# A change to a kernel

A Trainium2 kernel in raw Bass. Each change is traced through the code before it is run; then its result is given, and at the end why.

## The kernel

This version passes the check below. Parts that the changes do not touch are left out, as marked.

~~~python
import concourse.bass as bass
from concourse import mybir
from contextlib import ExitStack
class At:
    def __init__(self, i, c):
        self.i, self.c = i, c
    def lin(self, k, c0=0):
        c = k * self.c + c0
        return c if isinstance(self.i, int) else self.i * (2 * k) + c
    def half(self, k, back, c0=0):
        c = k * ((self.c - back) // 2) + c0
        return c if isinstance(self.i, int) else self.i * k + c
def adaln_kernel(nc, x, A, B, C, gamma, beta, wf, uf, bf, wi, ui, bi, wc, uc, bc, wo, uo, bo, in_c, cond, wmod, out):
    f32 = mybir.dt.float32
    f32r = mybir.dt.float32r
    i32 = mybir.dt.int32
    ALU = mybir.AluOpType
    ACT = mybir.ActivationFunctionType
    AX = mybir.AxisListType
    P = 128
    NB, S, D = x.shape
    K = P // NB
    L = S // K
    H = D // P
    SKIP = 8
    PAIRS = L // 2
    SP0 = SKIP // 2
    RP1 = PAIRS - SP0
    W = 2 * D
    GROUP = 8
    NG = PAIRS // GROUP
    GC = 2 * GROUP * K
    EPS = 1e-5
    TOL = 2.0 ** -18
    G0 = GROUP + 3
    O0 = G0 + GROUP
    UNITS2 = O0 + PAIRS + 2
    TAIL = G0 + PAIRS
    CS = G0 - 1
    C0W = 8
    R1LAG = 6
    UNITS1 = PAIRS + 4
    LATE = ["wf", "wi", "wc", "uf", "ui", "uc", "wo", "uo"]
    LOADS = {1: ["B", "A", "wmod", "C"], 2: ["affine"], 3: ["wf"], 4: ["wi"], 5: ["wc"], 6: ["bias"]}
    RAW = 8
    x_v = x.rearrange("b (k t) d -> (b k) (t d)", k=K)
    out_v = out.rearrange("b (k t) d -> (b k) (t d)", k=K)
    wmod_v = wmod.rearrange("(k p) n -> p k n", p=P)
    h_park = nc.dram_tensor("h_park", [PAIRS, P, W], f32, kind="Internal").ap()
    ctx = ExitStack()
    with ctx:
        def sb(name, shape, dt=f32):
            return ctx.enter_context(nc.sbuf_tensor(name, shape, dt))
        def sem(name):
            return ctx.enter_context(nc.semaphore(name))
        ident = sb("ident", [P, P])
        ones = sb("ones", [P, 1])
        mhalf = sb("mhalf", [P, 2])
        epst = sb("epst", [P, 2])
        AT = sb("AT", [P, H, D])
        uoT = sb("uoT", [P, H, D])
        SPLIT = ["C", "wf", "wi", "wc", "uf", "ui", "uc", "wo"]
        whi = {n: sb(n + "T_hi", [P, H, D], f32r) for n in SPLIT}
        wlo = {n: sb(n + "T_lo", [P, H, D], f32r) for n in SPLIT}
        gag = sb("gag", [P, D])
        gab = sb("gab", [P, D])
        cb1 = sb("cb1", [P, D])
        sbt = sb("sbt", [P, D])
        gbT = sb("gbT", [P, H, NB])
        bias = sb("bias", [P, 4, H])
        bias0 = sb("bias0", [P, 3, H])
        c0 = sb("c0", [P, H])
        c0hi = sb("c0hi", [P, H], f32r)
        c0lo = sb("c0lo", [P, H], f32r)
        state = sb("state", [P, PAIRS * W])
        hi = sb("hi", [P, 2, H, NB, GC], f32r)
        lo = sb("lo", [P, 2, H, NB, GC], f32r)
        xin = sb("xin", [P, 2, W])
        htok = sb("htok", [P, 2, W])
        h2tok = sb("h2tok", [P, W])
        y = sb("y", [P, W])[:, :]
        ow = sb("ow", [P, W])[:, :]
        pre = sb("pre", [P, D])
        hs = sb("hs", [P, 2, H, P])
        hs_hi = sb("hs_hi", [P, 2, H, P], f32r)
        hs_lo = sb("hs_lo", [P, 2, H, P], f32r)
        h_skip = sb("h_skip", [P, D])
        h_end = sb("h_end", [P, D])
        gf = sb("gf", [P, H, GC])
        gi = sb("gi", [P, H, GC])
        gg = sb("gg", [P, H, GC])
        cst = sb("cst", [P, H, GC])
        chi = sb("chi", [P, H, GC], f32r)
        clo = sb("clo", [P, H, GC], f32r)
        uvec = sb("uvec", [P, H, GC])
        whi["B"], wlo["B"] = chi, clo
        ca1, sa = uvec[:, 0, :], uvec[:, 1, :]
        hmT_hi, hmT_lo = (r[:, 0, 0, 0:4, :].rearrange("p (i c) n -> p i (c n)", i=2) for r in (hi, lo))
        st = sb("st", [P, 2, 6])
        stb = sb("stb", [P, 2, 6])
        mv = sb("mv", [P, 2, 2])
        mvb = sb("mvb", [P, 2, 2])
        ve = sb("ve", [P, 2])
        rstd = sb("rstd", [P, 2])
        rstdb = sb("rstdb", [P, 2])
        cnt = sb("cnt", [P, 1])
        miss = sb("miss", [1, 1])
        again = sb("again", [1, 1], i32)
        EARLY = ["B", "A", "C"]
        NAMES = EARLY + LATE
        at = RAW * W
        raw = {n: state[:, at + i * W:at + (i + 1) * W].rearrange("p (m d) -> p m d", m=H) for i, n in enumerate(EARLY)}
        at += len(EARLY) * W
        for i, n in enumerate(LATE):
            raw[n] = (gf, gi, gg)[i % 3][:, :, :]
        wm = [state[:, at + 2 * j * W:at + 2 * (j + 1) * W].rearrange("p (k n) -> p k n", k=H) for j in range(3)]
        at += 6 * W
        gamma_b = state[:, at:at + D]
        beta_b = state[:, at + D:at + 2 * D]
        cn = state[0:NB, at + W:at + W + D]
        csig = state[0:NB, at + W + D:at + 2 * W]
        at += 2 * W
        scT = state[:, at:at + H * NB].rearrange("p (k b) -> p k b", k=H)
        scE = state[:, at + D:at + D + H * P].rearrange("p (k b n) -> p k b n", k=H, b=NB)
        at += W
        ga = state[:, at:at + D]
        gmag = state[:, at + D:at + 2 * D]
        gs = state[:, at + 2 * D:at + 2 * D + H * NB].rearrange("p (k b) -> p k b", k=H)
        gm = state[:, at + 3 * D:at + 3 * D + H * NB].rearrange("p (k b) -> p k b", k=H)
        def bank(name):
            return ctx.enter_context(nc.psum_tensor(name, [P, 512], f32))
        psR, psC, psT, psF, psI, psG, psW, psO = (bank(n) for n in (
            "psR", "psC", "psT", "psF", "psI", "psG", "psW", "psO"))
        BANK = dict(zip(NAMES, (psI, psG, psI, psG, psO, psI, psG, psO, psI, psG, psO)))
        def place(name):
            before = [i for i in range(NAMES.index(name)) if BANK[NAMES[i]] is BANK[name]]
            last = before[-1] if before else None
            return last, sum(n in whi for n in NAMES[:last + 1]) if before else 0
        def nth_split(name):
            return sum(n in whi for n in NAMES[:NAMES.index(name)])
        def whole(name):
            if name == "B":
                return state[:, 0:W].rearrange("p (k d) -> p k d", k=H)
            if name == "C":
                return ow.rearrange("p (k d) -> p k d", k=H)
            return (cst, uvec)[LATE.index(name) % 2][:, :, :]
        def ow_of(u):
            return ow if u < TAIL else (y, h2tok[:, :], ow)[(u - TAIL) % 3]
        def psW_of(u):
            return psW if u < TAIL else (psF, psG, psW)[(u - TAIL) % 3]
        def psO_of(u):
            return psO if u < TAIL else (psI, psO)[(u - TAIL) % 2]
        def back_of(u):
            back = 1 if u <= TAIL else 2
            return back if has(u, O0 + back, PAIRS) and u != TAIL + 1 else None
        q_ident = sem("q_ident")
        q_table = sem("q_table")
        q_w = {n: sem("q_w_" + n) for n in NAMES}
        q_wm = [sem(f"q_wm{j}") for j in range(3)]
        q_cond = sem("q_cond")
        q_affine = sem("q_affine")
        q_bias = sem("q_bias")
        q_wT = sem("q_wT")
        q_whi = sem("q_whi")
        q_wcopy = sem("q_wcopy")
        q_wlo = sem("q_wlo")
        q_sig = sem("q_sig")
        q_silu = sem("q_silu")
        q_scTp = sem("q_scTp")
        q_scT = sem("q_scT")
        q_mod = sem("q_mod")
        q_tab = sem("q_tab")
        q_tables = sem("q_tables")
        q_uc0 = sem("q_uc0")
        q_bias0 = sem("q_bias0")
        a_x = [sem(f"a_xin{i}") for i in range(2)]
        a_stats = sem("a_stats")
        a_mv = sem("a_mv")
        a_ve = sem("a_ve")
        a_rstd = sem("a_rstd")
        a_tmp = sem("a_tmp")
        a_h = sem("a_h")
        a_park = [sem(f"a_park{i}") for i in range(2)]
        a_T = sem("a_T")
        a_hT = sem("a_hT")
        a_hl = sem("a_hl")
        a_sc = sem("a_sc")
        a_B = sem("a_B")
        a_xb = sem("a_xb")
        a_r = sem("a_r")
        a_pre = sem("a_pre")
        a_tanh = sem("a_tanh")
        a_end = sem("a_end")
        s_x = [sem(f"s_xin{i}") for i in range(2)]
        s_h = [sem(f"s_hin{i}") for i in range(2)]
        s_r = sem("s_r")
        s_pre = sem("s_pre")
        s_tanh = sem("s_tanh")
        s_hsh = sem("s_hsh")
        s_hsl = sem("s_hsl")
        s_skip = sem("s_skip")
        s_C = sem("s_C")
        s_y = sem("s_y")
        s_stA = sem("s_stA")
        s_mvA = sem("s_mvA")
        s_veA = sem("s_veA")
        s_rA = sem("s_rA")
        s_tmpA = sem("s_tmpA")
        s_xg = sem("s_xg")
        s_x1 = sem("s_x1")
        s_stB = sem("s_stB")
        s_mvB = sem("s_mvB")
        s_veB = sem("s_veB")
        s_rB = sem("s_rB")
        s_tmpB = sem("s_tmpB")
        s_scB = sem("s_scB")
        s_h2 = sem("s_h2")
        s_T = sem("s_T")
        s_hi = sem("s_hi")
        s_lo = sem("s_lo")
        s_gate = sem("s_gate")
        s_f = sem("s_f")
        s_i = sem("s_i")
        s_g = sem("s_g")
        s_fc = sem("s_fc")
        s_ig = sem("s_ig")
        s_c = sem("s_c")
        s_chi = sem("s_chi")
        s_clo = sem("s_clo")
        s_U = sem("s_U")
        s_u = sem("s_u")
        s_W = sem("s_W")
        s_ws = sem("s_ws")
        s_ot = sem("s_ot")
        s_ob = sem("s_ob")
        s_TO = sem("s_TO")
        s_fin = sem("s_fin")
        s_out = sem("s_out")
        k_diff = sem("k_diff")
        k_sum = sem("k_sum")
        k_flag = sem("k_flag")
        s_apart = sem("s_apart")
        of_start = [*q_w.values(), *q_wm, q_cond, q_affine, q_bias, q_wT, q_whi, q_wcopy, q_wlo, q_sig, q_silu, q_scTp,
                    q_scT, q_mod, q_tab, q_tables, q_uc0, q_bias0, *a_x, a_stats, a_mv, a_ve, a_rstd, a_tmp, a_h, *a_park, a_T, a_hT,
                    a_hl, a_sc, a_B, a_xb, a_r, a_pre, a_tanh, a_end]
        of_middle = [*s_x, *s_h, s_r, s_pre, s_tanh, s_hsh, s_hsl, s_skip, s_C, s_y, s_stA, s_mvA, s_veA, s_rA, s_tmpA,
                     s_xg, s_x1, s_stB, s_mvB, s_veB, s_rB, s_tmpB, s_scB, s_h2, s_T, s_hi, s_lo, s_gate, s_f, s_i, s_g,
                     s_fc, s_ig, s_c, s_chi, s_clo, k_diff, k_sum]
        of_end = [s_U, s_u, s_W, s_ws, s_ot, s_ob, s_TO, s_fin, s_out, k_flag, s_apart]
        r_over = sem("r_over")
        r_next = sem("r_next")
        def ranges(cuts, end):
            return list(zip(cuts, cuts[1:] + [end]))
        RUNS1 = ranges([*range(max(LOADS) + 2), RP1, RP1 + 1, RP1 + 2, RP1 + 3, RP1 + 4, RP1 + 5, RP1 + 6], UNITS1)
        cuts = {*range(G0 + 1), PAIRS, PAIRS + 1, PAIRS + 2, PAIRS + 3, O0 + 1, O0 + 2, *range(TAIL, UNITS2)}
        for g in range(NG + 1):
            cuts |= {G0 + GROUP * g, G0 + GROUP * g + 1, G0 + GROUP * g - 1}
        RUNS2 = ranges(sorted(c for c in cuts if c < UNITS2), UNITS2)
        def walk(eng, runs, unit):
            for a, b in runs:
                n = (b - a) // 2
                if n < 2:
                    n = 0
                if n:
                    with eng.Fori(0, n) as i:
                        unit(At(i, a), a)
                        unit(At(i, a + 1), a + 1)
                for c in range(a + 2 * n, b):
                    unit(At(0, c), c)
        def pair1(v, ref, back):
            return v.lin(1, SP0 - back) if ref - back < RP1 else v.lin(1, -RP1 - back)
        def has(ref, first, n):
            return first <= ref < first + n
        def grp(ref):
            return (ref - G0) // GROUP
        def pos(ref):
            return (ref - G0) % GROUP
        def row(p, off=0, n=W):
            return state[:, bass.ds(p * W + off, n)]
        def tposed(m):
            return psT[:, m * 2 * P:(m + 1) * 2 * P].rearrange("p (t b k) -> p t b k", t=2, b=NB)
        def ring(buf, v, ref, back, m):
            g, p = (ref - back) // GROUP, v.lin(1, -back - GROUP * ((ref - back) // GROUP))
            part = buf[:, g % 2, m, :, bass.ds(p * (2 * K), 2 * K)]
            return part.rearrange("p b (t k) -> p t b k", t=2)
        def apart(eng):
            eng.sem_inc(s_apart, 1)
        def rounds(eng, body, name):
            left = eng.alloc_register("rounds_" + name)
            eng.reg_mov(left, K)
            with eng.Fori(0, left) as r:
                body()
                eng.wait_ge(k_flag, 1)
                eng.reg_mov(left, eng.value_load(again[0:1, 0:1], min_val=0, max_val=K))
                eng.drain().then_inc(r_over, 1)
                eng.wait_ge(r_next, r + 1)
        block = ctx.enter_context(nc.Block())
        @block.sync
        def _(sp):
            weights = dict(zip(("A", "B", "C", "wf", "wi", "wc", "uf", "ui", "uc", "wo", "uo"),
                               (A, B, C, wf, wi, wc, uf, ui, uc, wo, uo)))
            def load(what):
                if what == "wmod":
                    for j in (1, 2):
                        sp.dma_start(wm[j], wmod_v[:, :, j * W:(j + 1) * W]).then_inc(q_wm[j], 16)
                elif what == "affine":
                    for dst, src in ((gamma_b, gamma), (beta_b, beta)):
                        sp.dma_start(dst, src.rearrange("(o n) -> o n", o=1).broadcast_to([P, D])).then_inc(q_affine, 16)
                elif what == "bias":
                    for j, src in enumerate((bf, bi, bc, bo)):
                        sp.dma_start(bias[:, j, :], src.rearrange("(m p) -> p m", p=P),
                                     allow_slow_non_contiguous=True).then_inc(q_bias, 16)
                    sp.dma_start(c0[:, :], in_c.rearrange("(m p) -> p m", p=P),
                                 allow_slow_non_contiguous=True).then_inc(q_bias, 16)
                else:
                    sp.dma_start(raw[what], weights[what].rearrange("(m p) d -> p m d", p=P)).then_inc(q_w[what], 16)
            def unit1(v, ref):
                if has(ref, 0, PAIRS):
                    if ref >= 2:
                        sp.wait_ge(a_tmp, v.lin(2, -2))
                    p = pair1(v, ref, 0)
                    sp.dma_start(xin[:, ref % 2, :], x_v[:, bass.ds(p * W, W)]).then_inc(a_x[ref % 2], 16)
                if has(ref, 2, PAIRS):
                    sp.wait_ge(a_h, v.lin(2, -2))
                    p = pair1(v, ref, 2)
                    sp.dma_start(h_park[bass.ds(p, 1), :, :].rearrange("o p w -> p (o w)"),
                                 htok[:, ref % 2, :]).then_inc(a_park[ref % 2], 16)
                for what in LOADS.get(ref, []):
                    load(what)
            def clear(sems):
                for s in sems:
                    sp.sem_clear(s)
            def unit2(v, ref):
                if has(ref, 0, PAIRS):
                    if ref >= 2:
                        sp.wait_ge(s_x1, v.lin(2, -2))
                    sp.dma_start(xin[:, ref % 2, :], x_v[:, bass.ds(v.lin(W), W)]).then_inc(s_x[ref % 2], 16)
                    sp.dma_start(htok[:, ref % 2, :],
                                 h_park[bass.ds(v.lin(1), 1), :, :].rearrange("o p w -> p (o w)")).then_inc(s_h[ref % 2], 16)
                if 1 <= ref < len(LATE) - 2:
                    sp.wait_ge(q_wT, len(EARLY) + ref)
                    load(LATE[ref + 2])
                back = back_of(ref)
                if back:
                    sp.wait_ge(s_fin, v.lin(1, 1 - O0 - back))
                    sp.dma_start(out_v[:, bass.ds(v.lin(W, -(O0 + back) * W), W)],
                                 row(v.lin(1, -O0 - back))).then_inc(s_out, 16)
                if ref == TAIL:
                    clear(of_start)
                if ref == TAIL + 4:
                    clear(of_middle)
            left = sp.alloc_register("rounds_sp")
            sp.reg_mov(left, K)
            with sp.Fori(0, left) as r:
                sp.dma_start(cn, cond).then_inc(q_cond, 16)
                sp.dma_start(wm[0], wmod_v[:, :, 0:W]).then_inc(q_wm[0], 16)
                walk(sp, RUNS1, unit1)
                sp.wait_ge(a_park[0], 16 * (PAIRS // 2))
                sp.wait_ge(a_park[1], 16 * (PAIRS // 2))
                sp.wait_ge(a_T, PAIRS)
                walk(sp, RUNS2, unit2)
                sp.wait_ge(s_out, 16 * PAIRS)
                sp.wait_ge(k_flag, 1)
                sp.reg_mov(left, sp.value_load(again[0:1, 0:1], min_val=0, max_val=K))
                sp.wait_ge(r_over, r * 4 + 4)
                apart(sp)
                clear(of_end)
                sp.sem_inc(r_next, 1)
        @block.gpsimd
        def _(pool):
            pool.memset(ident[:, :], 0.0).then_inc(q_ident, 1)
            pool.wait_ge(q_ident, 1)
            pool.affine_select(out=ident[:, :], in_=ident[:, :], compare_op=ALU.not_equal, fill=1.0, base=0,
                               pattern=[[-1, P]], channel_multiplier=1).then_inc(q_ident, 1)
            pool.memset(mhalf[:, :], -0.5).then_inc(q_ident, 1)
            pool.memset(ones[:, :], 1.0).then_inc(q_ident, 1)
            pool.memset(epst[:, :], EPS).then_inc(q_ident, 1)
            pool.memset(h_skip[:, :], 0.0).then_inc(q_ident, 1)
            pool.wait_ge(q_ident, 6)
            def weight(name):
                if name in whi:
                    pool.wait_ge(q_wcopy, nth_split(name) + 1)
                    pool.wait_ge(q_whi, NAMES.index(name) + 1)
                    pool.tensor_tensor(wlo[name][:, :, :], whole(name), whi[name][:, :, :].bitcast(f32),
                                       ALU.subtract).then_inc(q_wlo, 1)
            def unit1(v, ref):
                if has(ref, 1, PAIRS):
                    pool.wait_ge(a_mv, v.lin(2))
                    pool.tensor_tensor(ve[:, :], mv[:, :, 1], epst[:, :], ALU.add).then_inc(a_ve, 1)
                    pool.wait_ge(a_ve, v.lin(1))
                    pool.tensor_tensor(rstd[:, :], ve[:, :], mhalf[:, :], ALU.pow).then_inc(a_rstd, 1)
                    if ref == 1:
                        pool.wait_ge(q_tab, 2)
                    for tt in range(2):
                        pool.wait_ge(a_sc, v.lin(2, tt - 1))
                        h = htok[:, (ref - 1) % 2, tt * D:(tt + 1) * D]
                        pool.tensor_tensor(h, h, sa, ALU.add).then_inc(a_h, 1)
                if ref in (1, 4):
                    weight({1: "B", 4: "C"}[ref])
            def state_low(v, tt):
                pool.wait_ge(s_hsh, v.lin(2, -2 * CS + tt + 1))
                pool.tensor_tensor(hs_lo[:, tt, :, :], hs[:, tt, :, :], hs_hi[:, tt, :, :].bitcast(f32),
                                   ALU.subtract).then_inc(s_hsl, 1)
            def unit2(v, ref):
                if has(ref, 3, PAIRS):
                    pool.wait_ge(s_scB, v.lin(2, -4))
                    h2 = h2tok[:, :].rearrange("p (t d) -> p t d", t=2)
                    pool.tensor_tensor(h2, h2, sbt[:, :].rearrange("p (o d) -> p o d", o=1).broadcast_to([P, 2, D]),
                                       ALU.add).then_inc(s_h2, 1)
                if has(ref, G0 + 1, PAIRS):
                    pool.wait_ge(s_i, v.lin(2, -2 * G0))
                    pool.wait_ge(s_g, v.lin(2, -2 * G0))
                    pool.tensor_tensor(gi[:, :, :], gi[:, :, :], gg[:, :, :], ALU.mult).then_inc(s_ig, 1)
                if has(ref, CS, PAIRS - CS):
                    state_low(v, 0)
                if has(ref, 1, PAIRS):
                    pool.wait_ge(s_x[(ref - 1) % 2], v.half(16, 1, 16))
                    xg = xin[:, (ref - 1) % 2, :].rearrange("p (t d) -> p t d", t=2)
                    pool.tensor_tensor(xg, xg, gab[:, :].rearrange("p (o d) -> p o d", o=1).broadcast_to([P, 2, D]),
                                       ALU.add).then_inc(s_xg, 1)
                if has(ref, 2, PAIRS):
                    pool.wait_ge(s_mvB, v.lin(2, -2))
                    if ref >= 3:
                        pool.wait_ge(s_rA, v.lin(1, -1))
                    pool.tensor_tensor(ve[:, :], mvb[:, :, 1], epst[:, :], ALU.add).then_inc(s_veB, 1)
                    pool.wait_ge(s_veB, v.lin(1, -1))
                    pool.tensor_tensor(rstdb[:, :], ve[:, :], mhalf[:, :], ALU.pow).then_inc(s_rB, 1)
                if has(ref, 1, PAIRS):
                    pool.wait_ge(s_mvA, v.lin(2))
                    if ref >= 2:
                        pool.wait_ge(s_rB, v.lin(1, -1))
                    pool.tensor_tensor(ve[:, :], mv[:, :, 1], epst[:, :], ALU.add).then_inc(s_veA, 1)
                    pool.wait_ge(s_veA, v.lin(1))
                    pool.tensor_tensor(rstd[:, :], ve[:, :], mhalf[:, :], ALU.pow).then_inc(s_rA, 1)
                if has(ref, CS, PAIRS - CS):
                    state_low(v, 1)
                if 1 <= ref <= len(LATE):
                    weight(LATE[ref - 1])
                if has(ref, O0, PAIRS):
                    pool.wait_ge(s_ot, v.lin(1, -O0 + 1))
                    for m in range(H):
                        o4 = ow_of(ref)[:, m * GC:(m + 1) * GC].rearrange("p (t b k) -> p t b k", t=2, b=NB)
                        g4 = gbT[:, m:m + 1, :].rearrange("p o (b k) -> p o b k", k=1).broadcast_to([P, 2, NB, K])
                        pool.tensor_tensor(o4, o4, g4, ALU.mult).then_inc(s_ob, 1)
            def body():
                walk(pool, RUNS1, unit1)
                pool.wait_ge(q_tab, 16)
                walk(pool, RUNS2, unit2)
            rounds(pool, body, "pool")
        @block.scalar
        def _(act):
            act.wait_ge(q_ident, 6)
            act.activation(cnt[:, :], ones[:, :], ACT.Sigmoid).then_inc(q_table, 1)
            act.wait_ge(q_table, 1)
            def weight(name):
                act.wait_ge(q_wT, NAMES.index(name) + 1)
                if name in whi:
                    if name in LATE[2:]:
                        act.wait_ge(q_wlo, LATE.index(name) + 1)
                    act.activation(whole(name), BANK[name][:, :].rearrange("p (k d) -> p k d", k=H),
                                   ACT.Copy).then_inc(q_wcopy, 1)
                dst = {"A": AT, "uo": uoT}.get(name)
                dst = whi[name] if dst is None else dst
                act.activation(dst[:, :, :], BANK[name][:, :].rearrange("p (k d) -> p k d", k=H), ACT.Copy).then_inc(q_whi, 1)
            def prepare():
                act.wait_ge(q_cond, 16)
                act.activation(csig, cn, ACT.Sigmoid).then_inc(q_sig, 1)
                weight("B")
                weight("A")
            def tanhs(sem_in, sem_out, v, tt, back, apart):
                if not apart:
                    act.wait_ge(sem_in, v.lin(4, -4 * back + 2 * tt + H))
                    act.activation(hs[:, tt, :, :], pre[:, :].rearrange("p (m n) -> p m n", m=H), ACT.Tanh).then_inc(sem_out, H)
                    return
                for m in range(H):
                    act.wait_ge(sem_in, v.lin(4, -4 * back + 2 * tt + m + 1))
                    act.activation(hs[:, tt, m, :], pre[:, m * P:(m + 1) * P], ACT.Tanh).then_inc(sem_out, 1)
            def unit1(v, ref):
                rec = has(ref, R1LAG, RP1)
                if rec:
                    tanhs(a_pre, a_tanh, v, 0, R1LAG, True)
                if has(ref, 3, PAIRS):
                    act.wait_ge(a_T, v.lin(1, -2))
                    if ref >= 5:
                        act.wait_ge(a_B, v.lin(1, -4))
                    b = (ref - 3) % 2
                    act.activation(hmT_hi[:, b, :], (psT, psC)[b][:, :], ACT.Copy).then_inc(a_hT, 1)
                if rec:
                    tanhs(a_pre, a_tanh, v, 1, R1LAG, True)
                if has(ref, 4, PAIRS):
                    act.wait_ge(a_B, v.lin(1, -3))
                    act.activation(row(pair1(v, ref, 4)), (psW, psO)[ref % 2][:, :], ACT.Copy).then_inc(a_xb, 1)
                if has(ref, 1, PAIRS):
                    act.wait_ge(a_rstd, v.lin(1))
                    for tt in range(2):
                        act.wait_ge(a_tmp, v.lin(2, tt - 1))
                        h = htok[:, (ref - 1) % 2, tt * D:(tt + 1) * D]
                        act.activation(h, h, ACT.Copy, scale=rstd[:, tt:tt + 1]).then_inc(a_sc, 1)
                if ref == 3:
                    weight("C")
            def state_of(v, ref, tt):
                if ref > CS:
                    act.wait_ge(s_hsl, v.lin(2, -2 * CS + tt - 1))
                if ref < G0:
                    for m in range(H):
                        act.wait_ge(s_r, v.lin(4, 2 * tt + m + 1))
                        act.activation(hs[:, tt, m, :], (psR, psF)[m][:, 0:P], ACT.Tanh).then_inc(s_tanh, 1)
                else:
                    tanhs(s_pre, s_tanh, v, tt, G0, False)
                if ref >= CS:
                    act.wait_ge(s_tanh, v.lin(4, 2 * tt + 2))
                    if ref > CS:
                        act.wait_ge(s_C, v.lin(1))
                    act.activation(hs_hi[:, tt, :, :], hs[:, tt, :, :], ACT.Copy).then_inc(s_hsh, 1)
            def unit2(v, ref):
                if 1 <= ref <= len(LATE):
                    weight(LATE[ref - 1])
                if has(ref, 0, PAIRS):
                    state_of(v, ref, 0)
                if has(ref, G0 + 1, PAIRS) and pos(ref - 1) < GROUP - 1:
                    act.wait_ge(s_c, v.lin(1, -G0))
                    act.activation(chi[:, :, :], cst[:, :, :], ACT.Copy).then_inc(s_chi, 1)
                if has(ref, 3, PAIRS):
                    act.wait_ge(s_T, v.lin(1, -2))
                    for m in range(H):
                        act.activation(ring(hi, v, ref, 3, m), tposed(m), ACT.Copy).then_inc(s_hi, 1)
                if has(ref, 0, PAIRS):
                    state_of(v, ref, 1)
                if has(ref, O0, PAIRS) and pos(ref) == 0:
                    act.wait_ge(s_U, (ref - O0) // GROUP + 1)
                    if ref > O0:
                        act.wait_ge(s_ws, 2 * (ref - O0))
                    for m in range(H):
                        act.activation(uvec[:, m, :], psC[:, m * GC:(m + 1) * GC], ACT.Identity,
                                       bias=bias[:, 3, m:m + 1]).then_inc(s_u, 1)
                if has(ref, 2, PAIRS):
                    act.wait_ge(s_rB, v.lin(1, -1))
                    for tt in range(2):
                        act.wait_ge(s_tmpB, v.lin(2, tt - 3))
                        h2 = h2tok[:, tt * D:(tt + 1) * D]
                        act.activation(h2, h2, ACT.Copy, scale=rstdb[:, tt:tt + 1]).then_inc(s_scB, 1)
                if has(ref, O0, PAIRS):
                    act.wait_ge(s_ws, v.lin(2, -2 * O0 + 2))
                    act.activation(ow_of(ref), ow_of(ref), ACT.Tanh).then_inc(s_ot, 1)
                if has(ref, G0, PAIRS):
                    if ref > G0:
                        act.wait_ge(s_c, v.lin(1, -G0))
                    for n, (dst, src, fn, s) in enumerate(((gf, psF, ACT.Sigmoid, s_f), (gi, psI, ACT.Sigmoid, s_i),
                                                           (gg, psG, ACT.Tanh, s_g))):
                        act.wait_ge(s_gate, v.lin(3, -3 * G0 + n + 1))
                        if ref == G0 and n == 0:
                            act.wait_ge(q_bias0, 1)
                        with_bias = bias0 if pos(ref) == 0 else bias
                        for m in range(H):
                            act.activation(dst[:, m, :], src[:, m * GC:(m + 1) * GC], fn,
                                           bias=with_bias[:, n, m:m + 1]).then_inc(s, 1)
            def body():
                prepare()
                walk(act, RUNS1, unit1)
                act.wait_ge(q_bias, 16 * 5)
                walk(act, RUNS2, unit2)
            rounds(act, body, "act")
        @block.vector
        def _(dve):
            dve.wait_ge(q_ident, 6)
            n_tab = [0]
            def halfw(t, tt):
                return t[:, tt * D:(tt + 1) * D]
            def tab(ins):
                n_tab[0] += 1
                ins.then_inc(q_tab, 1)
            def tabs_done():
                dve.wait_ge(q_tab, n_tab[0])
# ... lines 574 to 587 left out
            def tables():
                dve.wait_ge(q_mod, 4)
                tab(dve.tensor_copy(sbt[:, :], psO[:, D:W]))
                tab(dve.tensor_scalar(cb1[:, :], psF[:, 0:D], 1.0, None, ALU.add))
                gbp = psR[:, D:D + H * NB].rearrange("p (k b) -> p k b", k=H)
                for src, up, down in ((psO[:, 0:D], ga, gmag), (gbp, gs, gm)):
                    tab(dve.tensor_scalar(up, src, 0.25, None, ALU.max))
                    tab(dve.tensor_scalar(down, src, -0.25, None, ALU.min))
            def more_tables():
# ... lines 597 to 609 left out
            def initial():
                dve.wait_ge(q_bias, 16 * 5)
                tab(dve.tensor_copy(c0hi[:, :], c0[:, :]))
                tabs_done()
                dve.tensor_tensor(c0lo[:, :], c0[:, :], c0hi[:, :].bitcast(f32), ALU.subtract).then_inc(q_tables, 1)
            def adds(sem_in, sem_out, v, tt, back, p, apart):
                if not apart:
                    dve.wait_ge(sem_in, v.lin(4, -4 * back + 2 * tt + H))
                    xb = row(p).rearrange("p (m t n) -> p m t n", m=H, t=2)[:, :, tt, :]
                    dve.tensor_tensor(pre[:, :].rearrange("p (m n) -> p m n", m=H),
                                      psR[:, 0:D].rearrange("p (m n) -> p m n", m=H), xb, ALU.add).then_inc(sem_out, H)
                    return
                for m in range(H):
                    dve.wait_ge(sem_in, v.lin(4, -4 * back + 2 * tt + m + 1))
                    xb = row(p, m * 2 * P + tt * P, P)
                    dve.tensor_tensor(pre[:, m * P:(m + 1) * P], (psR, psF)[m][:, 0:P], xb, ALU.add).then_inc(sem_out, 1)
            def unit1(v, ref):
                rec, norm = has(ref, R1LAG, RP1), has(ref, 1, PAIRS)
                src, dst = xin[:, (ref - 1) % 2, :], htok[:, (ref - 1) % 2, :]
                def count(tt):
                    if has(ref, 1, PAIRS - 1):
                        if tt == 0:
                            dve.wait_ge(a_x[ref % 2], v.half(16, 0, 16))
                            dve.wait_ge(a_mv, v.lin(2))
                            apart(dve)
                        dve.bn_stats(st[:, tt, :], halfw(xin[:, ref % 2, :], tt)).then_inc(a_stats, 1)
# ... lines 636 to 638 left out
                if norm:
# ... lines 640 to 650 left out
                    for tt in range(2):
                        dve.wait_ge(a_mv, v.lin(2, tt - 1))
                        dve.scalar_tensor_tensor(halfw(dst, tt), halfw(src, tt), mv[:, tt, 0:1], ca1,
                                                 ALU.subtract, ALU.mult).then_inc(a_tmp, 1)
                if rec:
                    adds(a_r, a_pre, v, 1, R1LAG, v.lin(1, SP0 - R1LAG), True)
# ... lines 657 to 782 left out
            def body():
                n_tab[0] = 0
                prepare()
                dve.tensor_copy(hs[:, 1, :, :], h_skip[:, :].rearrange("p (m n) -> p m n", m=H)).then_inc(a_end, 1)
                walk(dve, RUNS1, unit1)
                dve.wait_ge(a_tanh, 4 * RP1)
                dve.tensor_copy(h_end[:, :].rearrange("p (m n) -> p m n", m=H), hs[:, 1, :, :]).then_inc(a_end, 1)
                dve.wait_ge(a_end, 2)
# ... lines 791 to 797 left out
        def _(pe):
            pe.wait_ge(q_ident, 6)
            def table(j, ps):
                pe.wait_ge(q_wm[j], 16)
                for k in range(H):
                    last = pe.matmul(ps[:, :], scE[:, k, :, :].rearrange("p b n -> p (b n)"), wm[j][:, k, :],
                                     start=(k == 0), stop=(k == H - 1))
                last.then_inc(q_mod, 1)
# ... lines 806 to 819 left out
            def prepare():
                pe.wait_ge(q_silu, 1)
                for k in range(H):
                    last = pe.transpose(psR[:, k * NB:(k + 1) * NB], csig[:, k * P:(k + 1) * P], ident[0:NB, 0:NB])
                last.then_inc(q_scTp, 1)
                pe.wait_ge(q_scT, 2)
                table(0, psC)
                weight("B")
                weight("A")
            def tables():
                table(1, psO)
                table(2, psF)
                for m in range(H):
                    for k in range(H):
                        last = pe.matmul(psR[:, D + m * NB:D + (m + 1) * NB], wm[2][:, k, D + m * P:D + (m + 1) * P],
                                         scT[:, k, :], start=(k == 0), stop=(k == H - 1))
                last.then_inc(q_mod, 1)
# ... lines 837 to 853 left out
            def unit1(v, ref):
                rec = has(ref, R1LAG, RP1)
                if rec:
                    if ref == R1LAG:
# ... lines 858 to 901 left out
            def split3(ps, name, xhi, xlo, start, stop, at=0, columns=GC):
                n = 0
                for m in range(H):
                    for k in range(H):
                        for w, xx in ((whi, xhi), (whi, xlo), (wlo, xhi)):
                            n += 1
                            last = pe.matmul(ps[:, at + m * columns:at + (m + 1) * columns],
                                             w[name][:, k, m * P:(m + 1) * P], xx(k),
                                             start=(start and n == 1), stop=(stop and n == 6 * H), skip_group_check=True)
                return last
            def output(v, ref):
                if not has(ref, O0, PAIRS):
                    return
                if ref in (TAIL, TAIL + 1):
                    pe.wait_ge((s_f, s_g)[ref - TAIL], 2 * PAIRS)
                elif ref > O0:
                    pe.wait_ge(s_ws, v.lin(2, -2 * O0 if ref < TAIL else -2 * O0 - 4))
                og = (ref - O0) // GROUP
                p = v.lin(1, -O0 - GROUP * og)
                split3(psW_of(ref), "wo", lambda k: hi[:, og % 2, k, :, bass.ds(p * (2 * K), 2 * K)],
                       lambda k: lo[:, og % 2, k, :, bass.ds(p * (2 * K), 2 * K)], True, True).then_inc(s_W, 1)
# ... lines 923 to 941 left out
                def next_h(tt):
                    if ref < G0:
                        recur(s_tanh, s_tanh, s_r, v, tt, 0, ref == 0 and tt == 0, True,
                              lambda m: row(v.lin(1), m * 2 * P + tt * P, P))
                    else:
                        recur(s_tanh, s_tanh, s_r, v, tt, 0, False, False)
# ... lines 948 to 961 left out
                def gate_c(n):
                    if not gates or pos(ref) == 0:
                        return
                    if n == 0:
                        pe.wait_ge(s_chi, v.lin(1, -G0 - g))
                        pe.wait_ge(s_clo, v.lin(1, -G0 - g))
                    split3((psF, psI, psG)[n], ("uf", "ui", "uc")[n], lambda k: chi[:, k, :], lambda k: clo[:, k, :],
                           False, True).then_inc(s_gate, 1)
# ... lines 970 to 1038 left out
            def body():
                prepare()
                walk(pe, RUNS1, unit1)
                pe.wait_ge(q_whi, len(EARLY))
                pe.wait_ge(q_wlo, 2)
                walk(pe, RUNS2, unit2)
            rounds(pe, body, "pe")
_INS = ["L0_attn_x", "L0_attn_A", "L0_attn_B", "L0_attn_C", "L0_attn_gamma", "L0_attn_beta",
        "L0_ffn_wf", "L0_ffn_uf", "L0_ffn_bf", "L0_ffn_wi", "L0_ffn_ui", "L0_ffn_bi", "L0_ffn_wc", "L0_ffn_uc",
        "L0_ffn_bc", "L0_ffn_wo", "L0_ffn_uo", "L0_ffn_bo", "L0_ffn_in_c", "L0_c", "L0_wmod"]
def kernel(**inputs):
# ... lines 1050 to 1055 left out
    for name in _INS:
        a = _np.ascontiguousarray(inputs[name])
        arrays[f"in_{name}_dram"] = a
        args.append(nc.dram_tensor(f"in_{name}_dram", a.shape, _mybir.dt.from_np(a.dtype), kind="ExternalInput").ap())
    shape = inputs["L0_attn_x"].shape
    args.append(nc.dram_tensor("out_0_dram", shape, _mybir.dt.float32, kind="ExternalOutput").ap())
# ... lines 1062 to 1065 left out
~~~

## The check

Each version is built for the chip and then run in the instruction-level simulator with its race detector on. The run must end, and the outputs must be finite and agree with the reference within bounds. A version can fail by a data race, a semaphore race, a deadlock, NaN or inf, wrong values, a read of memory that it has not written, or a refusal by the build. The simulator fills memory that was never written with NaN and refuses most reads of bytes that still belong to an earlier tile.

## Change 1, to the kernel above

~~~diff
--- before.py
+++ after.py
@@ -22,7 +22,7 @@
     K = P // NB
     L = S // K
     H = D // P
-    SKIP = 8
+    SKIP = 16
     PAIRS = L // 2
     SP0 = SKIP // 2
     RP1 = PAIRS - SP0
@@ -42,7 +42,7 @@
     UNITS1 = PAIRS + 4
     LATE = ["wf", "wi", "wc", "uf", "ui", "uc", "wo", "uo"]
     LOADS = {1: ["B", "A", "wmod", "C"], 2: ["affine"], 3: ["wf"], 4: ["wi"], 5: ["wc"], 6: ["bias"]}
-    RAW = 8
+    RAW = 12
     x_v = x.rearrange("b (k t) d -> (b k) (t d)", k=K)
     out_v = out.rearrange("b (k t) d -> (b k) (t d)", k=K)
     wmod_v = wmod.rearrange("(k p) n -> p k n", p=P)
~~~

### Trace

1. Hunk 1: `SKIP` goes from 8 to 16. It feeds `SP0` (4 to 8), `RP1 = PAIRS - SP0`, `pair1`, the recurrence offset `SP0 - R1LAG`, and the cuts of `RUNS1`. Hunk 2: `RAW` goes from 8 to 12. It moves the start-up scratch inside `state`: `raw`, `wm`, `gamma_b`, `cn`, `scT`, `ga`, `gs`, `gm`.

2. Shapes: `wm` tiles of width W fill a 512-column bank, so D=256, H=2, W=512. `ow_of(ref)` splits GC as (2, NB, K), so GC=2P=256 and, from 16K, K=16, NB=8. PAIRS is not printed and stays symbolic.

3. Does moving the scratch let projections overwrite raw weights early? Projections go to `row(pair1(v, ref, 4))`, which is row SP0+ref-4. Before: ref 8 hits row 8, the first raw row. Now: ref 8 hits row 12, again the first raw row. The scratch spans 3+6+2+1+2=14 rows, 12..25, and row 25 is hit at ref 21; before, row 21 was hit at ref 21. The timing is unchanged. `whole("B")` at row 0 is rewritten only when pairs wrap, from ref 4+RP1. No buffer grows. This closes if PAIRS is at least 26; the state size is not printed.

4. Is the second phase still cut around the skip point? `RUNS2` has `range(G0 + 1)`, units 0..11, each alone, so a capture near pair 8 sits in a single unit. The capture itself is left out; nothing printed breaks there.

5. Recurrence of the first phase: `has(ref, R1LAG, RP1)` covers refs 6..RP1+5, and the cut at RP1+6 ends it. The `pair1` switch at `ref - back < RP1`, with backs 0, 2 and 4, falls on cuts RP1, RP1+2, RP1+4. Those close.

6. Do the remaining cuts still isolate the drain of the phase? `UNITS1 = PAIRS + 4`. With SP0=4, RP1+4 was PAIRS and RP1+6 was PAIRS+2, so the last range was [PAIRS+2, PAIRS+4): `n = 1`, set to 0, two straight units. With SP0=8, RP1+6 is PAIRS-2, so the last range is [PAIRS-2, PAIRS+4): six units, n=3, and `walk` makes a `Fori` of three trips.

7. Inside that loop `unit` gets `ref` PAIRS-2 and PAIRS-1 on every trip; only `v` advances. Trip 0 is units PAIRS-2, PAIRS-1, which is right. Trips 1 and 2 are units PAIRS..PAIRS+3, yet `has(ref, 0, PAIRS)`, `has(ref, 1, PAIRS)`, `has(ref, 2, PAIRS)` and `has(ref, 3, PAIRS)` remain true. So pairs numbered PAIRS.. are processed: x loads for j=PAIRS..PAIRS+3, norms to j=PAIRS+2, parks to j=PAIRS+1.

8. Are the phantom units out of bounds? `v.lin(1, -RP1)` gives pairs 8..11, legal addresses holding the same x. The parked values would repeat pairs 8 and 9. No address fault follows.

9. Can they hang? SP's wait on `a_tmp` at the last unit is 2(PAIRS+3)-2 = 2PAIRS+4, met by norms through j=PAIRS+1, and the printed producers on VectorE, ScalarE and GpSimd run the same phantom trips. The printed counts stay consistent; parts of the VectorE and TensorE bodies are left out.

10. Is the handover to the second phase still ordered? SP waits `a_park[0]` and `a_park[1]` at 16*(PAIRS//2), and `a_T` at PAIRS. Those totals cover j up to PAIRS-1. The parks j=PAIRS and PAIRS+1 would bring each to 16*(PAIRS//2)+16, which nothing there awaits.

11. Next `unit2` ref 0 issues, with no wait (`ref >= 2` is false), a load into `xin[:, 0, :]` and a load into `htok[:, 0, :]`. PAIRS is even by the `PAIRS//2` split. In the last unit VectorE runs the norm of j=PAIRS+2, reading `xin[:, 0]` and writing `htok[:, 0]`; its `a_tmp` reaches 2PAIRS+6. SP has awaited only 2PAIRS+4 on `a_tmp` and 2PAIRS+4 on `a_h` (j=PAIRS+1). ScalarE's scale and GpSimd's add on `htok[:, 0]` follow, equally unawaited. `a_T` at PAIRS concerns earlier pairs.

12. Does the queue order close it? The phantom park reads `htok[:, 0]` on the SP queue and the new load writes it from the same queue. The Trainium skill states that DMAs through the same engine are not ordered and that the completion semaphore is the ordering available. The VectorE accesses are on another engine entirely. Nothing closes it.

13. Later consequences: the extra `a_park` increments have no printed wait before `clear(of_start)` at TAIL, and phantom writes to `h_park` pairs 8 and 9 meet the reads at units 8 and 9. Those come after units 0 and 1.

14. Weighing: the scratch move is consistent; the collapsed drain is the fault, independent of PAIRS. The unordered accesses to `xin` and `htok` at the start of the second phase are met first, ahead of any semaphore clear or value comparison. The forecast is a data race.

Verdict before the run: it fails with a data race (chance of passing: 4 in 100).

### Result

The version failed with a data race.

~~~text
RaceCondition: Single-core race (core 0)
WRITE(xin) without proper synchronization with prior op READ(xin) which is DVE instruction #357, but this WRITE is only synchronized with DVE instructions through #351. The current op is SDMA packets on HWDGE queue of SP (qSPDynamicHW) engines 0,1,2,3,4,5,6,7,8,9,10,11,12,13,14,15 (#87 on engine 0).
Prior Instruction I-3643 : DVE TensorScalarPtr wait:S[a_mv]>=R[DVE_tmp_3640] out=[dt.float32@htok_set:[[1024, 128], [1, 256]]] in=[dt.float32@xin_set:[[1024, 128], [1, 256]], dt.float32@mv_set:[[4, 128], [1, 1]], dt.float32@uvec_set:[[512, 128], [1, 256]]] op0=AluOpType.subtract reverse0=False op1=AluOpType.mult reverse1=False apply_transpose=False is_tensor_scalar_addr=False is_scalar_tensor_tensor=True is_tensor_tensor_scan=False negate_second_output=False  update:S[a_tmp]++1
Current Instruction I-222 :  SP DMACopy wait:S[a_T]>=32 out=[dt.float32@xin_set:[[1024, 128], [1, 512]]] in=[dt.float32@in_L0_attn_x_dram_set:[[16384, 128], [1, 512]]] queue=qSPDynamicHW mode=Copy oob_is_err=True cce_op=AluOpType.bypass single_packet=False ant_dge_precooked=True  update:S[s_xin0]+=16
~~~

## Trying a fix

Steps 6, 7 and 11 found it. `a_T` at 32 gives `PAIRS` = 32: SP's `xin` load overtakes DVE #357, a phantom norm from the folded range [30, 36); only #351 is covered. `RUNS1` must also cut at `PAIRS`, `PAIRS + 1` and `PAIRS + 2`.

~~~diff
--- before.py
+++ after.py
@@ -252,5 +252,5 @@
         def ranges(cuts, end):
             return list(zip(cuts, cuts[1:] + [end]))
-        RUNS1 = ranges([*range(max(LOADS) + 2), RP1, RP1 + 1, RP1 + 2, RP1 + 3, RP1 + 4, RP1 + 5, RP1 + 6], UNITS1)
+        RUNS1 = ranges(sorted({*range(max(LOADS) + 2), *range(RP1, RP1 + 7), *range(PAIRS, PAIRS + 3)}), UNITS1)
         cuts = {*range(G0 + 1), PAIRS, PAIRS + 1, PAIRS + 2, PAIRS + 3, O0 + 1, O0 + 2, *range(TAIL, UNITS2)}
         for g in range(NG + 1):
~~~

Units 30 to 35 become straight code: [30, 32) and [34, 36) are too short for a `Fori`, and 32 and 33 stand alone. No phantom pair remains, and SP's `a_h` wait at unit 33 reaches 64, covering every norm before `unit2` loads `xin`. The set keeps the old cuts for `SKIP = 8`. The remaining risk is in left-out lines: the capture at the skip point, or a wait that assumed the recurrence ends at unit 33. Chance of passing: 81 in 100.

The patched version passed the check.

The run confirms that the pair loop in the drain was the fault; it was not run on a chip. The patch cures it, adds no wait and keeps both hunks; the drain gives up only its `Fori`. The cause's "must also cut at `PAIRS`, `PAIRS + 1` and `PAIRS + 2`" is too strong: a single cut at 33 leaves ranges of three units, which `walk` runs straight. The printed cuts of `RUNS2` do not depend on `SKIP`.

## Why change 1 failed

The rule is from the code: `has` sees `ref`, never the trip, so a looped range may not cross a boundary that it tests. With `SKIP = 8` the last range held two units, too few for a `Fori`. The Trainium skill states that engines run in parallel with only semaphores between them. The phantom norm also writes `htok[:, 0, :]`, which `unit2` reloads, so a chip could be harmed too (not run).

The trace in hindsight. The forecast of the trace was right. The deciding steps that hold are 6, 7 and 11. The result settles `PAIRS` at 32, so the 26 rows asked for in step 3 exist. It names the `xin` half of step 11; the `htok` half, and the `a_park` and `h_park` consequences in step 13, were not run to a report. The patched version has no phantom units, so these go with them. Steps 4 and 9 rested partly on left-out lines, and said so. Step 12 goes too far for the phantom park and the new load of `htok[:, 0]`: within one ring, a later packet's write comes after an earlier packet's read, so that pair is unordered only where its packets lie on different DMA engines. Its point about the VectorE accesses stands.

To carry over. When a constant moves the cuts of a software-pipelined loop, recompute every range with numbers and check that no range looped by `walk` crosses a boundary tested on `ref`, the drain after the last item included.
